# A change to a kernel

A Trainium2 kernel in raw Bass. Each change is traced through the code before it is run; then its result is given, and at the end why.

## The kernel

This version passes the check below. Parts that the changes do not touch are left out, as marked.

~~~python
from contextlib import ExitStack
import concourse.bass as bass
from concourse import mybir
ALU = mybir.AluOpType
ACT = mybir.ActivationFunctionType
F32 = mybir.dt.float32
F32R = mybir.dt.float32r
BF16 = mybir.dt.bfloat16
I32 = mybir.dt.int32
U32 = mybir.dt.uint32
U16 = mybir.dt.uint16
AX_X = mybir.AxisListType.X
P = 128
LN_EPS = 1e-5
ROUTER_EPS = 1e-8
CLAMP = 10000.0
def at_least(eng, sem, value):
    if not isinstance(value, int) or value > 0:
        eng.wait_ge(sem, value)
def pick(buf, t):
# ... lines 21 to 26 stand in the diff
    INNER = Wq.shape[1]
    DH = 64
    H = INNER // DH
    E = rwT.shape[1]
    FF2 = guT.shape[2]
    FF = FF2 // 2
    N = B * SEQ
    NT = N // P
    CK = CD // 2
    KD = D // P
    KF = FF // P
    HQ = 4
    UPT = H // HQ
    TPI, GPI = 4, 2
    UPI = UPT * TPI
    NI = NT // TPI
# ... lines 43 to 47 left out
    NBLK = -(-PW // P)
    LASTB = PW - (NBLK - 1) * P
    pieces = [(b, j) for b in range(NBLK) for j in range(HQ) if j * NKB < min((b + 1) * P, PW) and (j + 1) * NKB > b * P]
    blk_cols = [[k for k, pc in enumerate(pieces) if pc[0] == b] for b in range(NBLK)]
    VC = len(pieces) * DH
    REG = N + P
# ... lines 54 to 59 stand in the diff
        def sem(name):
            return ctx.enter_context(nc.semaphore(name))
# ... lines 62 to 91 stand in the diff
            wq_hi = asb("wq_hi", [P, KD, INNER], F32R)
            wq_lo = asb("wq_lo", [P, KD, INNER], F32R)
            wo_hi = asb("wo_hi", [P, INNER // P, D], F32R)
            wo_lo = asb("wo_lo", [P, INNER // P, D], F32R)
            k_hi = asb("k_hi", [P, H // 2, B, 2 * NKB], F32R)
# ... lines 97 to 100 left out
            xn = asb("xn", [P, 2, 2, D])
            xT_hi = asb("xT_hi", [P, KD, GT], F32R)
            xT_lo = asb("xT_lo", [P, KD, GT], F32R)
            with ExitStack() as early:
                wk = early.enter_context(nc.sbuf_tensor("wk", [CK, 2, INNER], F32))
                wq_raw = early.enter_context(nc.sbuf_tensor("wq_raw", [P, KD, INNER], F32))
            q_hi, q_lo = [None, None], [None, None]
# ... lines 108 to 113 stand in the diff
            rsum = asb("rsum", [P, H // 2])
            pT = [asb(f"pT{n}", [P, NBLK, P]) for n in range(2)]
            o_sb = asb("o_sb", [P, INNER])
            oT_hi = asb("oT_hi", [P, INNER // P, P], F32R)
            oT_lo = asb("oT_lo", [P, INNER // P, P], F32R)
# ... lines 119 to 126 left out
            lg = asb("lg", [P, TPI, E]); lmax = asb("lmax", [P, TPI]); lsh = asb("lsh", [P, TPI, E]); ex = asb("ex", [P, TPI, E])
            esum = asb("esum", [P, TPI]); erec = asb("erec", [P, TPI]); pr = [asb(f"pr{n}", [P, TPI, E]) for n in range(2)]
            gate = asb("gate", [P, 2, TPI]); pick1 = asb("pick1", [P, 2, TPI, E]); top = asb("top", [P, TPI, E]); topm = asb("topm", [P, TPI])
            chosen = asb("chosen", [P, TPI, E], BF16)
# ... lines 131 to 139 stand in the diff
            FIRST_BANK = [0, 1, 0, 1, 0]
            TURN, LOGIT, COUNT = 11, 12, 14
            LG0 = 2 * P
            def tile_at(i, n):
# ... lines 144 to 146 left out
            def _(sp):
                for b in range(B):
                    sp.dma_start(ctx_pad[:, b, :, P:P + NKB], ctxT[b].rearrange("(c p) k -> p c k", p=CK)).then_inc(s["ctx_in"], 16)
                sp.dma_start(wk[:, :, :], Wk.rearrange("(c p) n -> p c n", p=CK)).then_inc(s["wk_in"], 16)
                for n in (0, 2, 1, 3):
                    sp.dma_start(x1[:, 4 * n:4 * n + 4, :], x.rearrange("b (t p) d -> p (b t) d", p=P)[:, 4 * n:4 * n + 4, :]).then_inc(s["x_in"][n], 16)
                    if n == 0:
                        sp.dma_start(wq_raw[:, :, :], Wq.rearrange("(c p) n -> p c n", p=P)).then_inc(s["wq_in"], 16)
                        sp.dma_start(wv[:, :, :], Wv.rearrange("(c p) n -> p c n", p=CK)).then_inc(s["wv_in"], 16)
                for dst, src in ((gx, g_x), (gf, g_f), (bo_b, bo), (gamma_b, gamma), (beta_b, beta)):
                    sp.dma_start(dst[:, :], src.partition_broadcast(P)).then_inc(s["small_in"], 16)
                sp.dma_start(rw[:, :, :], rwT.rearrange("(c p) e -> p c e", p=P)).then_inc(s["small_in"], 16)
                sp.dma_start(wo_raw[:, :, :], Wo.rearrange("(c p) n -> p c n", p=P)).then_inc(s["wo_in"], 16)
                sp.wait_ge(s["zero"], 1)
                sp.dma_start(queue[DUMMY:DUMMY + P, :], zrow[:, :]).then_inc(s["zero_q"], 16)
                sp.dma_start(out[N:N + P, :], zrow[:, 0:D]).then_inc(s["zero_q"], 16)
                with sp.Fori(0, NI) as i:
                    sp.wait_ge(s["out0"], i + 1)
                    for b in range(B):
                        dst = out[bass.ds((b * (SEQ // P) + 2 * i) * P, 2 * P), :].rearrange("(t p) d -> p t d", p=P)
# ... lines 167 to 172 stand in the diff
                nc.gpsimd.memset(ctx_pad[:, :, :, P + NKB:], 0.0).then_inc(s["const"], 1)
                nc.gpsimd.memset(ident[:, :], 0.0)
                nc.gpsimd.memset(before[:, :], 1.0)
                nc.gpsimd.memset(ones[:, :], 1.0)
# ... lines 177 to 182 left out
                nc.gpsimd.drain()
                nc.gpsimd.affine_select(out=ident[:, :], in_=ident[:, :], compare_op=ALU.not_equal, fill=1.0,
                                        base=0, pattern=[[-1, P]], channel_multiplier=1)
                nc.gpsimd.affine_select(out=before[:, :], in_=before[:, :], compare_op=ALU.is_gt, fill=0.0,
# ... lines 187 to 193 stand in the diff
                    nc.gpsimd.tensor_tensor(vare[:, par, :], mv[:, par, :, 1], eps[:, 0:2], ALU.add)
                    nc.gpsimd.drain()
                    nc.gpsimd.tensor_tensor(rstd[:, par, :], vare[:, par, :], neg_half[:, 0:2], ALU.pow).then_inc(s["xrstd"], 1)
                rstd_step(0, 0)
                rstd_step(0, 1)
                pool.wait_ge(s["wq_in"], 16)
                for c in range(KD):
                    nc.gpsimd.tensor_copy(wq_hi[:, c, :], wq_raw[:, c, :]).then_inc(s["wq_hi"], 1)
                    pool.wait_ge(s["wq_hi"], c + 1)
                    nc.gpsimd.tensor_tensor(wq_lo[:, c, :], wq_raw[:, c, :], wq_hi[:, c, :].bitcast(F32), ALU.subtract).then_inc(s["wq_lo"], 1)
                pool.wait_ge(s["tanh"], 1)
                nc.gpsimd.tensor_scalar(bo_b[:, :], bo_b[:, :], tgx[:, 0:1], None, ALU.mult)
                nc.gpsimd.drain()
                def add_bias(i, gl):
                    pool.wait_ge(s["xn"], GPI * i + gl + 1)
# ... lines 209 to 211 left out
                    last.then_inc(s["xres"], 1)
# ... lines 213 to 215 left out
                for c in range(4):
                    part = slice(2 * c, 2 * c + 2)
                    nc.gpsimd.tensor_copy(wo_hi[:, part, :], wo_raw[:, part, :]).then_inc(s["wo_split"], 1)
                    pool.wait_ge(s["wo_split"], 2 * c + 1)
                    nc.gpsimd.tensor_tensor(wo_lo[:, part, :], wo_raw[:, part, :], wo_hi[:, part, :].bitcast(F32), ALU.subtract).then_inc(s["wo_split"], 1)
                def route_rstd(i, k):
                    pool.wait_ge(s[("stat1", "stat2")[k]], i)
                    nc.gpsimd.tensor_tensor(vare_b[:, k, :], mv_b[:, k, :, 1], eps[:, 0:TPI], ALU.add)
                    nc.gpsimd.drain()
                    nc.gpsimd.tensor_tensor(rstd_b[:, k, :], vare_b[:, k, :], neg_half[:, 0:TPI], ALU.pow).then_inc(s[("rs1", "rs2")[k]], 1)
# ... lines 226 to 281 left out
            def _(pe):
# ... lines 283 to 292 left out
                def group_job(g, par, k, banks, free):
                    at = M_BANK[banks[k]]
# ... lines 295 to 316 left out
                def scores(i, u):
                    par, w = (u // 8) % 2, u % 8
                    for hf in range(2):
# ... lines 320 to 323 left out
                        tok = ((u // UPT) % 2) * P
# ... lines 325 to 331 left out
                def transpose_probs(i, u):
# ... lines 333 to 336 left out
                    for b in range(NBLK):
                        rows = P if b < NBLK - 1 else LASTB
                        dst = (TA if b < 3 else TB)[0:rows, (b % 3) * P:(b % 3 + 1) * P]
# ... lines 340 to 343 left out
                def attend(i, u, waits=False):
# ... lines 345 to 351 left out
                    at = O_BANK[(u % UPT) // 2]
                    col0 = (u % 2) * HQ * DH
                    g = u % UPT
                    for b in range(NBLK):
                        rows = P if b < NBLK - 1 else LASTB
# ... lines 357 to 363 left out
                def transpose_out(i, u):
                    half = (u % UPT) // 2
# ... lines 366 to 418 left out
                def slot(i, u):
# ... lines 420 to 436 left out
                    if w in JOB_SLOT and not (last and u >= 8):
                        k = JOB_SLOT[w]
                        def free():
# ... lines 440 to 466 left out
                for b in range(B):
                    for m in range(len(pieces) // 2):
                        at = bank[2 + n % 4]
                        if n >= 4:
                            pe.wait_ge(s["vdone"], n - 3)
                        for a in range(2):
                            blk, j = pieces[2 * m + a]
                            lo = P + blk * P - j * NKB
# ... lines 475 to 498 left out
            def _(act):
# ... lines 500 to 502 left out
                for m in range(H // 2):
                    act.wait_ge(s["kp"], m + 1)
                    for a in range(2):
                        half = slice(a * DH, (a + 1) * DH)
# ... lines 507 to 509 left out
                def high_part(g, k, banks, par):
                    act.wait_ge(s["proj"][k], g + 1)
                    at = M_BANK[banks[k]]
# ... lines 513 to 529 left out
                def transposed_out(i, u):
                    half = (u % UPT) // 2
# ... lines 532 to 539 left out
                def slot(i, u):
                    first = isinstance(i, int) and i == 0
                    last = isinstance(i, int) and i == NI - 1
                    if not first and u == TURN + 1:
                        turned_features(i)
                    if not first and u == LOGIT + 2:
                        router_exp(i)
                    ahead = exps(i, u + 2) if not (last and u + 2 >= UPI) else iter(())
                    next(ahead, None)
                    act.wait_ge(s["ptA"], UPI * i + u + 1)
                    nc.scalar.copy(pT[u % 2][:, 0:3, :].rearrange("p b t -> p (b t)"), TA[:, 0:3 * P]).then_inc(s["ptA_sb"], 1)
                    if u % 2 == 0 and not (first and u < UPT):
                        transposed_out(i, u)
                    next(ahead, None)
                    w, g = u % 8, GPI * i + u // 8 + 1
                    if w in JOB_SLOT and not (last and u >= 8):
                        high_part(g, JOB_SLOT[w], JOB_BANK, (u // 8 + 1) % 2)
# ... lines 557 to 565 left out
                        slot(i, u)
                for u in range(UPI):
                    slot(NI - 1, u)
                transposed_out(NI, 0)
# ... lines 570 to 575 stand in the diff
                def then(ins):
                    v.drain()
                    return ins
                for k in (k_hi, k_lo):
                    nc.vector.memset(k[DH:P, :, :, 0:NKB].bitcast(F32), 0.0)
                    last = nc.vector.memset(k[0:DH, :, :, NKB:2 * NKB].bitcast(F32), 0.0)
                last.then_inc(s["k_zero"], 1)
                def token_stats(i, gl):
# ... lines 584 to 586 left out
                    nc.vector.drain()
                    for j in range(2):
                        last = nc.vector.bn_aggr(mv[:, par, j, :], stat6[:, par, j, :])
                    last.then_inc(s["xstat"], 1)
                def normalise(i, gl):
                    par = gl % 2
                    dve.wait_ge(s["xrstd"], GPI * i + gl + 1)
# ... lines 594 to 596 left out
                    last.then_inc(s["xn"], 1)
                def low_part(g, k, banks, par):
                    dve.wait_ge(s["proj_hi"][k], g + 1)
                    at = M_BANK[banks[k]]
# ... lines 601 to 615 left out
                def scale_out(i, u):
                    half = (u % UPT) // 2
# ... lines 618 to 626 left out
                def transposed_out(i, u):
                    half = (u % UPT) // 2
                    part = slice(4 * half, 4 * half + 4)
# ... lines 630 to 676 left out
                    v.tensor_copy(xfT[:, 4:8, :].rearrange("p c t -> p (c t)"), TB[:, :]).then_inc(s["xfT_sb"][1], 1)
# ... lines 678 to 730 left out
                def slot(i, u):
                    first = isinstance(i, int) and i == 0
                    last = isinstance(i, int) and i == NI - 1
                    if not first:
                        route_step_early(i, u)
                    ahead = maxima(i, u + 2) if not (last and u + 2 >= UPI) else iter(())
                    next(ahead, None)
                    if u % 2 == 1 and not (first and u < 2):
                        scale_out(i, u - 2)
                    dve.wait_ge(s["ptB"], UPI * i + u + 1)
                    nc.vector.tensor_copy(pT[u % 2][:, 3:5, :].rearrange("p b t -> p (b t)"), TB[:, 0:2 * P]).then_inc(s["ptB_sb"], 1)
                    if u % 2 == 0 and not (first and u < UPT):
                        transposed_out(i, u)
                    next(ahead, None)
                    w, g = u % 8, GPI * i + u // 8 + 1
                    if w in JOB_SLOT and not (last and u >= 8):
                        low_part(g, JOB_SLOT[w], JOB_BANK, (u // 8 + 1) % 2)
                    if w % UPT == UPT - 1 and not (first and u < UPT):
                        add_residual(i, u)
                        if u == 3:
                            block_stats(i, TPI - 1)
                        else:
                            block_stats(i + 1, u // UPT - 1)
                    if w == 3 and not last:
                        token_stats(i + 1, u // 8)
                    if w == 6 and not last:
                        normalise(i + 1, u // 8)
                    if not first:
                        route_step(i, u)
                        route_step_late(i, u)
# ... lines 761 to 765 left out
                for m in range(H // 2):
                    dve.wait_ge(s["k_hi"], m + 1)
                    for a in range(2):
                        half, keys = slice(a * DH, (a + 1) * DH), slice(a * NKB, (a + 1) * NKB)
# ... lines 770 to 779 left out
                for b in range(B):
                    for m in range(len(pieces) // 2):
                        dve.wait_ge(s["vp"], n + 1)
                        nc.vector.tensor_copy(vdiag[:, b, :, 2 * m * DH:(2 * m + 2) * DH],
                                              bank[2 + n % 4][:, :].rearrange("p (g c) -> p g c", g=H // HQ)).then_inc(s["vdone"], 1)
                        n += 1
                nc.vector.drain()
                nc.vector.memset(TB[96:P, P:2 * P], 0.0).then_inc(s["vdone"], 1)
                for n in range(4):
                    dve.wait_ge(s["x_in"][n], 16)
# ... lines 790 to 811 left out
                v.drain()
                dve.wait_ge(s["zero"], 1)
                then(v.tensor_tensor(padf[:, :], base_cnt[:, :], region0[:, 0, :], ALU.add))
                then(v.tensor_scalar(padf[:, :], padf[:, :], lane[:, 0:1], None, ALU.add))
                v.tensor_copy(pad[:, :], padf[:, :]).then_inc(s["pads"], 1)
# ... lines 817 to 1015 stand in the diff
    import numpy as _np
    import concourse.bacc as _bacc
    from concourse import mybir as _mybir
    from concourse.bass_utils import run_bass_kernel_spmd as _run
# ... lines 1020 to 1024 left out
    B, SEQ, D = laid['x'].shape
# ... lines 1026 to 1035 left out
~~~

## The check

Each version is built for the chip and then run in the instruction-level simulator with its race detector on. The run must end, and the outputs must be finite and agree with the reference within bounds. A version can fail by a data race, a semaphore race, a deadlock, NaN or inf, wrong values, a read of memory that it has not written, or a refusal by the build. The simulator fills memory that was never written with NaN and refuses most reads of bytes that still belong to an earlier tile. The race detector takes semaphore waits and drains, with what follows from them, as order. Queue order serves between TensorE's matmuls and transposes, except in the row-tile case below; on another engine it does not order a compute instruction's write after an earlier compute instruction's read, whatever the distance. It also counts as data races, when nothing orders them, two engines on one PSUM bank and 32-partition quadrant, reads included; two matmuls from different row tiles of one tiling mode into one bank and quadrant; and two Pool instructions in which different Q7 cores both read or both write the same 16 partitions, the cores being counted from each operand's start partition. A wait on an engine's compute instruction covers its earlier compute instructions. Most reads of SBUF or PSUM bytes last written under another tensor's name are refused, padding included.

## Change 1, to the kernel above

~~~diff
--- before.py
+++ after.py
@@ -21,6 +21,10 @@
     if isinstance(t, int):
         return buf[:, t, :]
     return buf[:, bass.ds(t, 1), :].rearrange("p a d -> p (a d)")
+def pick_cols(buf, t, col, n):
+    if isinstance(t, int):
+        return buf[:, t, col:col + n]
+    return buf[:, bass.ds(t, 1), col:col + n].rearrange("p a d -> p (a d)")
 def gated_xattn_moe(nc, x, ctxT, g_x, g_f, Wq, Wk, Wv, Wo, bo, gamma, beta, rwT, guT, dnT, out):
     B, SEQ, D = x.shape
     CD, NKB = ctxT.shape[1], ctxT.shape[2]
@@ -54,6 +58,10 @@
     MT = (2 * N - E) // P + E
     DUMMY = E * REG
     RW = D + 1
+    RT = 2 * N // P // E
+    LOOPS = MT // RT
+    CHUNK = KF * D
+    FIRST_CHUNKS = [(), (), (0, 1), (2,)]
     with ExitStack() as ctx:
         def sb(name, shape, dt=F32):
             return ctx.enter_context(nc.sbuf_tensor(name, shape, dt))
@@ -62,30 +70,56 @@
         bank = [ctx.enter_context(nc.psum_tensor(f"bank{n}", [P, 512], F32)) for n in range(8)]
         S_BANK, TA, TB, O_BANK, M_BANK = bank[0:2], bank[2], bank[3], bank[4:6], bank[6:8]
         queue = nc.dram_tensor("expert_queue", [E * REG + P, RW], F32)
-        ident = sb("ident", [P, P])
-        before = sb("before", [P, P], BF16)
-        ones = sb("ones", [P, P], BF16)
-        neg_half = sb("neg_half", [P, 8])
-        eps = sb("eps", [P, 8])
-        tie_rank = sb("tie_rank", [P, TPI, E])
-        region0 = sb("region0", [P, TPI, E])
-        token_no = sb("token_no", [P, NT], I32)
-        gx = sb("gx", [P, 1]); gf = sb("gf", [P, 1])
-        tgx = sb("tgx", [P, 1]); tgf = sb("tgf", [P, 1])
-        bo_b = sb("bo_b", [P, D]); gamma_b = sb("gamma_b", [P, D]); beta_b = sb("beta_b", [P, D])
-        rw = sb("rw", [P, KD, E])
-        table = sb("table", [P, 2, MT], U16)
-        x1 = sb("x1", [P, NT, D])
-        base_cnt = sb("base_cnt", [P, E])
         s = {}
         for name in ("const ctx_in wk_in wv_in wq_in wo_in small_in ffn_in tanh wq_hi wq_lo kp k_hi k_lo vp vdone "
                      "stat1 rs1 stat2 rs2 xin out0 out0_q xf0 xf xfT_ps logits lg_read lsh ex chosen pos_ps row_sb rows_q "
-                     "k_zero zero pads table zero_q wo_split "
+                     "k_zero zero pads order zero_q wo_split "
                      "ptA ptB ptA_sb ptB_sb pv y y_sb "
-                     "xstat xrstd xn xres").split():
+                     "xstat xrstd xn xres "
+                     "w_in w_hi w_lo eT_ps eT_hi eT_lo e_gate e_silu e_up e_hid e_hT_ps e_hT_hi e_hT_lo e_y e_ysb e_tok e_idx e_add").split():
             s[name] = sem("s_" + name)
-        for name, n in dict(xfT_sb=2, ot_hi=2, x_in=4, scores=2, smax=2, exp=2, o_sb=2, ot_ps=2, ot_sb=2, proj=5, proj_hi=5, proj_sb=5).items():
+        for name, n in dict(xq_in=2, xfT_sb=2, ot_hi=2, x_in=4, scores=2, smax=2, exp=2, o_sb=2, ot_ps=2, ot_sb=2, proj=5, proj_hi=5, proj_sb=5).items():
             s[name] = [sem(f"s_{name}{k}") for k in range(n)]
+        ident = sb("ident", [P, P])
+        gx = sb("gx", [P, 1]); gf = sb("gf", [P, 1])
+        tgx = sb("tgx", [P, 1]); tgf = sb("tgf", [P, 1])
+        table = sb("table", [P, 2, MT], U16)
+        order = sb("order", [P, E], U16)
+        with ExitStack() as fctx:
+            def fsb(name, shape, dt=F32):
+                return fctx.enter_context(nc.sbuf_tensor(name, shape, dt))
+            with ExitStack() as early:
+                gu_raw = early.enter_context(nc.sbuf_tensor("gu_raw", [P, E, KD * FF2], F32))
+                dn_raw = early.enter_context(nc.sbuf_tensor("dn_raw", [P, E, KF * D], F32))
+            gu_lo = fsb("gu_lo", [P, E, KD * FF2], F32R)
+            dn_lo = fsb("dn_lo", [P, E, KF * D], F32R)
+            gu_hi = fsb("gu_hi", [P, E, KD * FF2], F32R)
+            dn_hi = fsb("dn_hi", [P, E, KF * D], F32R)
+            xq = [fsb(f"xq{n}", [P, RW]) for n in range(2)]
+            tok = [fsb(f"tok{n}", [P, 1], U32) for n in range(2)]
+            to_row = fsb("to_row", [P, 1], U32); no_offset = fsb("no_offset", [P, 1], U32)
+            xqT_hi = fsb("xqT_hi", [P, KD, P], F32R)
+            xqT_lo = fsb("xqT_lo", [P, KD, P], F32R)
+            hid = [fsb(f"hid{n}", [P, FF]) for n in range(2)]
+            hidT_hi = fsb("hidT_hi", [P, KF, P], F32R)
+            hidT_lo = fsb("hidT_lo", [P, KF, P], F32R)
+            yq = [fsb(f"yq{n}", [P, D]) for n in range(2)]
+        G_BANK, U_BANK, XT_BANK, HT_BANK, Y_BANK = bank[0:2], bank[2:4], bank[4], bank[5], bank[6:8]
+        def load_weights(sp, rank):
+            e = sp.value_load(order[0:1, rank:rank + 1] if isinstance(rank, int) else order[0:1, bass.ds(rank, 1)], min_val=0, max_val=E - 1)
+            for src, raw in ((guT, gu_raw), (dnT, dn_raw)):
+                w = src[bass.ds(e, 1)].rearrange("a (c p) f -> p (a c) f", p=P)
+                sp.dma_start(pick(raw, rank).rearrange("p (c f) -> p c f", f=src.shape[2]), w).then_inc(s["w_in"], 16)
+        CHUNKS = [(gu_raw, gu_hi, gu_lo, 0), (gu_raw, gu_hi, gu_lo, CHUNK), (dn_raw, dn_hi, dn_lo, 0)]
+        def split_high(act, rank, n):
+            raw, hi, _, col = CHUNKS[n]
+            act.wait_ge(s["w_in"], 32 * (rank + 1))
+            nc.scalar.copy(pick_cols(hi, rank, col, CHUNK), pick_cols(raw, rank, col, CHUNK)).then_inc(s["w_hi"], 1)
+        def split_low(dve, rank, n):
+            raw, hi, lo, col = CHUNKS[n]
+            dve.wait_ge(s["w_hi"], len(CHUNKS) * rank + n + 1)
+            nc.vector.tensor_tensor(pick_cols(lo, rank, col, CHUNK), pick_cols(raw, rank, col, CHUNK),
+                                    pick_cols(hi, rank, col, CHUNK).bitcast(F32), ALU.subtract).then_inc(s["w_lo"], 1)
         with ExitStack() as actx:
             def asb(name, shape, dt=F32):
                 return actx.enter_context(nc.sbuf_tensor(name, shape, dt))
@@ -108,6 +142,17 @@
             for n in (1, 0):
                 q_hi[n] = asb(f"q_hi{n}", [P, H // 2, GT], F32R)
                 q_lo[n] = asb(f"q_lo{n}", [P, H // 2, GT], F32R)
+            before = asb("before", [P, P], BF16)
+            ones = asb("ones", [P, P], BF16)
+            neg_half = asb("neg_half", [P, 8])
+            eps = asb("eps", [P, 8])
+            tie_rank = asb("tie_rank", [P, TPI, E])
+            region0 = asb("region0", [P, TPI, E])
+            token_no = asb("token_no", [P, NT], I32)
+            bo_b = asb("bo_b", [P, D]); gamma_b = asb("gamma_b", [P, D]); beta_b = asb("beta_b", [P, D])
+            rw = asb("rw", [P, KD, E])
+            x1 = asb("x1", [P, NT, D])
+            base_cnt = asb("base_cnt", [P, E])
             nmax = asb("nmax", [P, 4, HQ])
             probs = [asb(f"probs{n}", [P, PW]) for n in range(4)]
             psum_row = asb("psum_row", [P, 2, H])
@@ -131,9 +176,11 @@
             pos = asb("pos", [P, TPI, E]); posm = asb("posm", [P, 2, TPI, E]); rowf = asb("rowf", [P, 2, TPI]); row = asb("row", [P, 2, TPI], U32)
             rows = asb("rows", [P, 2, TPI, RW])
             padf = asb("padf", [P, E]); pad = asb("pad", [P, E], U32); lane = asb("lane", [P, 1]); zrow = asb("zrow", [P, RW])
-            cnt1 = asb("cnt1", [P, E]); cnti = asb("cnti", [P, E], I32); tiles = asb("tiles", [P, E]); cum = asb("cum", [P, E]); one8 = asb("one8", [P, E])
-            slot_no = asb("slot_no", [P, MT]); past = asb("past", [P, MT, E]); pastt = asb("pastt", [P, MT, E])
-            ej = asb("ej", [P, MT]); sj = asb("sj", [P, MT]); rj = asb("rj", [P, MT])
+            cnt1 = asb("cnt1", [P, E]); cnti = asb("cnti", [P, E], I32); tiles = asb("tiles", [P, E]); key = asb("key", [P, E])
+            rank_e = asb("rank_e", [P, E]); order_f = asb("order_f", [P, E]); start = asb("start", [P, E]); end = asb("end", [P, E])
+            expert_no = asb("expert_no", [P, E]); ahead_of = asb("ahead_of", [P, E, E]); at_rank = asb("at_rank", [P, E, E])
+            slot_no = asb("slot_no", [P, MT]); past = asb("past", [P, MT, E]); within = asb("within", [P, MT, E])
+            rank_j = asb("rank_j", [P, MT]); row_j = asb("row_j", [P, MT]); none_left = asb("none_left", [P, MT])
             block = actx.enter_context(nc.Block())
             JOB_SLOT = {0: 0, 1: 1, 2: 2, 4: 3, 5: 4}
             JOB_BANK = [0, 1, 0, 0, 1]
@@ -167,6 +214,12 @@
                         sp.dma_start(dst, out0[:, 2 * b:2 * b + 2, :]).then_inc(s["out0_q"], 16)
                 sp.wait_ge(s["out0_q"], 32 * NI)
                 sp.wait_ge(s["zero_q"], 32)
+                sp.wait_ge(s["order"], 1)
+                sp.wait_ge(s["pos_ps"], NI)
+                for rank in range(2):
+                    if rank > 0:
+                        sp.wait_ge(s["w_in"], 32 * rank)
+                    load_weights(sp, rank)
             @block.gpsimd
             def _(pool):
                 nc.gpsimd.memset(ctx_pad[:, :, :, 0:P], 0.0)
@@ -187,7 +240,7 @@
                                         base=0, pattern=[[1, P]], channel_multiplier=-1).then_inc(s["const"], 1)
                 nc.gpsimd.iota(lane[:, :], [[0, 1]], base=0, channel_multiplier=1, allow_small_or_imprecise_dtypes=True)
                 nc.gpsimd.iota(slot_no[:, :], [[1, MT]], base=0, channel_multiplier=0, allow_small_or_imprecise_dtypes=True)
-                nc.gpsimd.memset(one8[:, :], 1.0)
+                nc.gpsimd.iota(expert_no[:, :], [[1, E]], base=0, channel_multiplier=0, allow_small_or_imprecise_dtypes=True)
                 def rstd_step(i, par):
                     g = GPI * i + par
                     pool.wait_ge(s["xstat"], g + 1)
@@ -570,6 +623,8 @@
                 transposed_out(NI, 2)
                 turned_features(NI)
                 router_exp(NI)
+                for n in range(len(CHUNKS)):
+                    split_high(act, 0, n)
             @block.vector
             def _(dve):
                 v = nc.vector
@@ -817,199 +872,246 @@
                 then(v.tensor_scalar(cnt1[:, :], base_cnt[:, :], float(P - 1), None, ALU.add))
                 then(v.tensor_copy(cnti[:, :], cnt1[:, :]))
                 then(v.tensor_scalar(cnti[:, :], cnti[:, :], P.bit_length() - 1, None, ALU.logical_shift_right))
-                then(v.tensor_copy(tiles[:, :], cnti[:, :]))
-                then(v.tensor_tensor_scan(cum[:, :], one8[:, :], tiles[:, :], 0.0, ALU.mult, ALU.add))
+                then(v.tensor_scalar(tiles[:, :], cnti[:, :], 1, None, ALU.max))
+                then(v.scalar_tensor_tensor(key[:, :], tiles[:, :], float(E), expert_no[:, :], ALU.mult, ALU.subtract))
+                by_expert = [P, E, E]
+                then(v.tensor_tensor(ahead_of[:, :, :], key[:, :].unsqueeze(1).to_broadcast(by_expert), key[:, :].unsqueeze(2).to_broadcast(by_expert), ALU.is_gt))
+                then(v.tensor_reduce(rank_e[:, :], ahead_of[:, :, :], AX_X, ALU.add))
+                then(v.tensor_tensor(at_rank[:, :, :], expert_no[:, :].unsqueeze(2).to_broadcast(by_expert), rank_e[:, :].unsqueeze(1).to_broadcast(by_expert), ALU.is_equal))
+                then(v.tensor_tensor(at_rank[:, :, :], at_rank[:, :, :], expert_no[:, :].unsqueeze(1).to_broadcast(by_expert), ALU.mult))
+                then(v.tensor_reduce(order_f[:, :], at_rank[:, :, :], AX_X, ALU.add))
+                v.tensor_copy(order[:, :], order_f[:, :]).then_inc(s["order"], 1)
+                then(v.tensor_tensor(ahead_of[:, :, :], ahead_of[:, :, :], tiles[:, :].unsqueeze(1).to_broadcast(by_expert), ALU.mult))
+                then(v.tensor_reduce(start[:, :], ahead_of[:, :, :], AX_X, ALU.add))
+                then(v.tensor_tensor(end[:, :], start[:, :], tiles[:, :], ALU.add))
                 by_slot = [P, MT, E]
-                then(v.tensor_tensor(past[:, :, :], slot_no[:, :].unsqueeze(2).to_broadcast(by_slot), cum[:, :].unsqueeze(1).to_broadcast(by_slot), ALU.is_ge))
-                then(v.tensor_reduce(ej[:, :], past[:, :, :], AX_X, ALU.add))
-                then(v.tensor_tensor(pastt[:, :, :], past[:, :, :], tiles[:, :].unsqueeze(1).to_broadcast(by_slot), ALU.mult))
-                then(v.tensor_reduce(sj[:, :], pastt[:, :, :], AX_X, ALU.add))
-                then(v.tensor_tensor(rj[:, :], slot_no[:, :], sj[:, :], ALU.subtract))
-                then(v.scalar_tensor_tensor(rj[:, :], ej[:, :], float(REG // P), rj[:, :], ALU.mult, ALU.add))
-                then(v.tensor_scalar(rj[:, :], rj[:, :], float(DUMMY // P), None, ALU.min))
-                then(v.tensor_scalar(ej[:, :], ej[:, :], float(E - 1), None, ALU.min))
-                v.tensor_copy(table[:, 0, :], ej[:, :])
-                v.tensor_copy(table[:, 1, :], rj[:, :]).then_inc(s["table"], 1)
-        with ExitStack() as fctx:
-            def fsb(name, shape, dt=F32):
-                return fctx.enter_context(nc.sbuf_tensor(name, shape, dt))
-            gu_w = fsb("gu_w", [P, E * KD, FF2])
-            dn_w = fsb("dn_w", [P, E * KF, D])
-            xq = [fsb(f"xq{n}", [P, RW]) for n in range(2)]
-            tok = [fsb(f"tok{n}", [P, 1], U32) for n in range(2)]
-            to_row = fsb("to_row", [P, 1], U32); no_offset = fsb("no_offset", [P, 1], U32)
-            xqT = [fsb(f"xqT{n}", [P, KD, P]) for n in range(2)]
-            act_g = [fsb(f"act_g{n}", [P, FF]) for n in range(2)]
-            hid = [fsb(f"hid{n}", [P, FF]) for n in range(2)]
-            hidT = fsb("hidT", [P, KF, P])
-            yq = [fsb(f"yq{n}", [P, D]) for n in range(2)]
-            for name in "guw_in dnw_in eT_ps eT_sb e_gate e_silu e_up e_hid e_hT_ps e_hT_sb e_y e_ysb e_tok e_idx".split():
-                s[name] = sem("s_" + name)
-            s["xq_in"] = [sem(f"s_xq_in{n}") for n in range(2)]
-            s["e_add"] = sem("s_e_add")
-            G_BANK, U_BANK, XT_BANK, HT_BANK, Y_BANK = bank[0:2], bank[2:4], bank[4], bank[5], bank[6]
-            LOOPS = (MT - 1) // 2
-            block = fctx.enter_context(nc.Block())
-            @block.sync
-            def _(sp):
-                for e in range(E):
-                    sp.dma_start(gu_w[:, e * KD:(e + 1) * KD, :], guT[e].rearrange("(c p) f -> p c f", p=P)).then_inc(s["guw_in"], 16)
-                    sp.dma_start(dn_w[:, e * KF:(e + 1) * KF, :], dnT[e].rearrange("(c p) d -> p c d", p=P)).then_inc(s["dnw_in"], 16)
-                def load(i, p, free=True):
-                    j = 2 * i + p
-                    r = sp.value_load(table[0:1, 1, bass.ds(j, 1)] if not isinstance(j, int) else table[0:1, 1, j:j + 1], min_val=0, max_val=DUMMY // P)
-                    if free:
-                        sp.wait_ge(s["eT_ps"], j - 1)
-                        sp.wait_ge(s["e_tok"], j - 1)
-                    sp.dma_start(xq[p][:, :], queue[bass.ds(r * P, P), :]).then_inc(s["xq_in"][p], 16)
-                load(0, 0, False)
-                load(0, 1, False)
-                with sp.Fori(1, LOOPS) as i:
-                    for p in range(2):
-                        load(i, p)
-                load(LOOPS, 0)
-            @block.gpsimd
-            def _(pool):
-                def tokens(i, p):
-                    j = 2 * i + p
-                    pool.wait_ge(s["xq_in"][p], 16 * (i + 1))
-                    at_least(pool, s["e_idx"], j - 1)
-                    nc.gpsimd.tensor_tensor(tok[p][:, :], xq[p][:, D:RW].bitcast(U32), no_offset[:, :], ALU.add).then_inc(s["e_tok"], 1)
-                def scatter_add(i, p):
-                    j = 2 * i + p
-                    pool.wait_ge(s["e_ysb"], j + 1)
-                    pool.wait_ge(s["e_tok"], j + 1)
-                    at_least(pool, s["e_add"], 16 * j)
-                    nc.gpsimd.tensor_tensor(to_row[:, :], tok[p][:, :], no_offset[:, :], ALU.add).then_inc(s["e_idx"], 1)
-                    nc.gpsimd.drain()
-                    nc.gpsimd.indirect_dma_start(out[:, :], bass.IndirectOffsetOnAxis(to_row[:, 0:1], 0), yq[p][:, :], None,
-                                                 compute_op=ALU.add).then_inc(s["e_add"], 16)
-                nc.gpsimd.memset(no_offset[:, :], 0)
+                slots = slot_no[:, :].unsqueeze(2).to_broadcast(by_slot)
+                v.tensor_tensor(past[:, :, :], slots, end[:, :].unsqueeze(1).to_broadcast(by_slot), ALU.is_ge)
+                then(v.tensor_tensor(within[:, :, :], slots, start[:, :].unsqueeze(1).to_broadcast(by_slot), ALU.is_ge))
+                v.tensor_reduce(rank_j[:, :], past[:, :, :], AX_X, ALU.add)
+                then(v.tensor_tensor(within[:, :, :], within[:, :, :], past[:, :, :], ALU.subtract))
+                then(v.scalar_tensor_tensor(start[:, :], expert_no[:, :], -float(REG // P), start[:, :], ALU.mult, ALU.add))
+                then(v.tensor_tensor(past[:, :, :], slots, start[:, :].unsqueeze(1).to_broadcast(by_slot), ALU.subtract))
+                then(v.tensor_tensor(past[:, :, :], past[:, :, :], within[:, :, :], ALU.mult))
+                then(v.tensor_reduce(row_j[:, :], past[:, :, :], AX_X, ALU.add))
+                then(v.tensor_scalar(none_left[:, :], rank_j[:, :], float(E), float(DUMMY // P), ALU.is_ge, ALU.mult))
+                then(v.tensor_tensor(row_j[:, :], row_j[:, :], none_left[:, :], ALU.add))
+                then(v.tensor_scalar(rank_j[:, :], rank_j[:, :], float(E - 1), None, ALU.min))
+                v.tensor_copy(table[:, 0, :], rank_j[:, :])
+                v.tensor_copy(table[:, 1, :], row_j[:, :])
+                for n in range(len(CHUNKS)):
+                    split_low(dve, 0, n)
+        block = ctx.enter_context(nc.Block())
+        @block.sync
+        def _(sp):
+            def load(i, p, free=True):
+                j = RT * i + p
+                r = sp.value_load(table[0:1, 1, bass.ds(j, 1)] if not isinstance(j, int) else table[0:1, 1, j:j + 1], min_val=0, max_val=DUMMY // P)
+                if free:
+                    sp.wait_ge(s["eT_ps"], j - 1)
+                    sp.wait_ge(s["e_tok"], j - 1)
+                sp.dma_start(xq[p % 2][:, :], queue[bass.ds(r * P, P), :]).then_inc(s["xq_in"][p % 2], 16)
+            def slot(i, p):
+                load(i + (p + 2) // RT, (p + 2) % RT)
+                if p == 1:
+                    sp.wait_ge(s["w_in"], 32 * (i + 2))
+                    load_weights(sp, i + 2)
+            load(0, 0, False)
+            load(0, 1, False)
+            for p in range(RT):
+                slot(0, p)
+            with sp.Fori(1, E - 2) as i:
+                for p in range(RT):
+                    slot(i, p)
+            with sp.Fori(E - 2, LOOPS) as i:
+                for p in range(RT):
+                    load(i + (p + 2) // RT, (p + 2) % RT)
+            for j in range(RT * LOOPS + 2, MT):
+                load(*divmod(j, RT))
+        @block.gpsimd
+        def _(pool):
+            def tokens(i, p):
+                j = RT * i + p
+                pool.wait_ge(s["xq_in"][p % 2], 16 * ((RT // 2) * i + p // 2 + 1))
+                at_least(pool, s["e_idx"], j - 1)
+                nc.gpsimd.tensor_tensor(tok[p % 2][:, :], xq[p % 2][:, D:RW].bitcast(U32), no_offset[:, :], ALU.add).then_inc(s["e_tok"], 1)
+            def scatter_add(i, p):
+                j = RT * i + p
+                pool.wait_ge(s["e_ysb"], j + 1)
+                pool.wait_ge(s["e_tok"], j + 1)
+                at_least(pool, s["e_add"], 16 * j)
+                nc.gpsimd.tensor_tensor(to_row[:, :], tok[p % 2][:, :], no_offset[:, :], ALU.add).then_inc(s["e_idx"], 1)
                 nc.gpsimd.drain()
-                tokens(0, 0)
-                tokens(0, 1)
-                scatter_add(0, 0)
-                with pool.Fori(1, LOOPS) as i:
-                    tokens(i, 0)
-                    scatter_add(i - 1, 1)
-                    tokens(i, 1)
-                    scatter_add(i, 0)
-                tokens(LOOPS, 0)
-                scatter_add(LOOPS - 1, 1)
-                scatter_add(LOOPS, 0)
-                pool.wait_ge(s["e_add"], 16 * MT)
-            @block.tensor
-            def _(pe):
-                pe.wait_ge(s["guw_in"], 16 * E)
-                pe.wait_ge(s["dnw_in"], 16 * E)
-                def transpose_rows(i, p):
-                    j = 2 * i + p
-                    pe.wait_ge(s["xq_in"][p], 16 * (i + 1))
-                    at_least(pe, s["eT_sb"], j)
-                    for c in range(KD):
-                        last = nc.tensor.transpose(XT_BANK[:, c * P:(c + 1) * P], xq[p][:, c * P:(c + 1) * P], ident[:, :])
-                    last.then_inc(s["eT_ps"], 1)
-                def expert_of(j):
-                    return pe.value_load(table[0:1, 0, bass.ds(j, 1)] if not isinstance(j, int) else table[0:1, 0, j:j + 1], min_val=0, max_val=E - 1)
-                def up(i, p, e, half, at, done, free):
-                    j = 2 * i + p
-                    pe.wait_ge(s["eT_sb"], j + 1)
-                    at_least(pe, s[free], j - 1)
-                    for c in range(KD):
-                        w = gu_w[:, bass.ds(e * KD + c, 1), half * FF:(half + 1) * FF].rearrange("p a f -> p (a f)")
-                        last = nc.tensor.matmul(at[p][:, :], xqT[p][:, c, :], w, start=(c == 0), stop=(c == KD - 1))
-                    last.then_inc(s[done], 1)
-                def transpose_hidden(i, p):
-                    j = 2 * i + p
-                    pe.wait_ge(s["e_hid"], j + 1)
-                    at_least(pe, s["e_hT_sb"], j)
-                    for c in range(KF):
-                        last = nc.tensor.transpose(HT_BANK[:, c * P:(c + 1) * P], hid[p][:, c * P:(c + 1) * P], ident[:, :])
-                    last.then_inc(s["e_hT_ps"], 1)
-                def down(i, p, e):
-                    j = 2 * i + p
-                    pe.wait_ge(s["e_hT_sb"], j + 1)
-                    at_least(pe, s["e_ysb"], j)
-                    for c in range(KF):
-                        w = dn_w[:, bass.ds(e * KF + c, 1), :].rearrange("p a d -> p (a d)")
-                        last = nc.tensor.matmul(Y_BANK[:, 0:D], hidT[:, c, :], w, start=(c == 0), stop=(c == KF - 1))
-                    last.then_inc(s["e_y"], 1)
-                def slot(i, p, more=True):
-                    e = expert_of(2 * i + p)
-                    before_it = (i - 1 + p, 1 - p)
-                    behind = not (isinstance(i, int) and i == 0 and p == 0)
-                    if more:
-                        transpose_rows(i + p, 1 - p)
-                    up(i, p, e, 0, G_BANK, "e_gate", "e_silu")
-                    if behind:
-                        transpose_hidden(*before_it)
-                    up(i, p, e, 1, U_BANK, "e_up", "e_hid")
-                    if behind:
-                        down(*before_it, expert_of(2 * i + p - 1))
-                transpose_rows(0, 0)
-                slot(0, 0)
-                slot(0, 1)
-                with pe.Fori(1, LOOPS) as i:
-                    slot(i, 0)
-                    slot(i, 1)
-                slot(LOOPS, 0, more=False)
-                transpose_hidden(LOOPS, 0)
-                down(LOOPS, 0, expert_of(2 * LOOPS))
-            @block.scalar
-            def _(act):
-                def rows_T(i, p):
-                    j = 2 * i + p
-                    act.wait_ge(s["eT_ps"], j + 1)
-                    nc.scalar.copy(xqT[p][:, :, :].rearrange("p c t -> p (c t)"), XT_BANK[:, 0:KD * P]).then_inc(s["eT_sb"], 1)
-                def silu(i, p):
-                    j = 2 * i + p
-                    act.wait_ge(s["e_gate"], j + 1)
-                    at_least(act, s["e_hid"], j - 1)
-                    nc.scalar.activation(act_g[p][:, :], G_BANK[p][:, :], ACT.Silu).then_inc(s["e_silu"], 1)
-                def scaled(i, p):
-                    j = 2 * i + p
-                    act.wait_ge(s["e_y"], j + 1)
-                    at_least(act, s["e_add"], 16 * (j - 1))
-                    nc.scalar.activation(yq[p][:, :], Y_BANK[:, 0:D], ACT.Copy, scale=tgf[:, 0:1]).then_inc(s["e_ysb"], 1)
-                rows_T(0, 0)
-                rows_T(0, 1)
-                silu(0, 0)
-                rows_T(1, 0)
-                silu(0, 1)
-                scaled(0, 0)
-                with act.Fori(1, LOOPS) as i:
-                    rows_T(i, 1)
-                    silu(i, 0)
-                    scaled(i - 1, 1)
-                    rows_T(i + 1, 0)
-                    silu(i, 1)
-                    scaled(i, 0)
-                silu(LOOPS, 0)
-                scaled(LOOPS - 1, 1)
-                scaled(LOOPS, 0)
-            @block.vector
-            def _(dve):
-                def gated(i, p):
-                    j = 2 * i + p
-                    dve.wait_ge(s["e_silu"], j + 1)
-                    dve.wait_ge(s["e_up"], j + 1)
-                    nc.vector.tensor_tensor(hid[p][:, :], act_g[p][:, :], U_BANK[p][:, :], ALU.mult).then_inc(s["e_hid"], 1)
-                def hidden_T(i, p):
-                    j = 2 * i + p
-                    dve.wait_ge(s["e_hT_ps"], j + 1)
-                    at_least(dve, s["e_y"], j)
-                    nc.vector.tensor_copy(hidT[:, :, :].rearrange("p c t -> p (c t)"), HT_BANK[:, :]).then_inc(s["e_hT_sb"], 1)
-                gated(0, 0)
-                hidden_T(0, 0)
-                gated(0, 1)
-                with dve.Fori(1, LOOPS) as i:
-                    hidden_T(i - 1, 1)
-                    gated(i, 0)
-                    hidden_T(i, 0)
-                    gated(i, 1)
-                hidden_T(LOOPS - 1, 1)
-                gated(LOOPS, 0)
-                hidden_T(LOOPS, 0)
+                nc.gpsimd.indirect_dma_start(out[:, :], bass.IndirectOffsetOnAxis(to_row[:, 0:1], 0), yq[p % 2][:, :], None,
+                                             compute_op=ALU.add).then_inc(s["e_add"], 16)
+            def slot(i, p):
+                if not (isinstance(i, int) and RT * i + p + 1 >= MT):
+                    tokens(i + (p + 1) // RT, (p + 1) % RT)
+                scatter_add(i, p)
+            nc.gpsimd.memset(no_offset[:, :], 0)
+            nc.gpsimd.drain()
+            tokens(0, 0)
+            for p in range(RT):
+                slot(0, p)
+            with pool.Fori(1, LOOPS) as i:
+                for p in range(RT):
+                    slot(i, p)
+            for j in range(RT * LOOPS, MT):
+                slot(*divmod(j, RT))
+            pool.wait_ge(s["e_add"], 16 * MT)
+        @block.tensor
+        def _(pe):
+            def transpose_rows(i, p):
+                j = RT * i + p
+                pe.wait_ge(s["xq_in"][p % 2], 16 * ((RT // 2) * i + p // 2 + 1))
+                at_least(pe, s["eT_lo"], j)
+                for c in range(KD):
+                    last = nc.tensor.transpose(XT_BANK[:, c * P:(c + 1) * P], xq[p % 2][:, c * P:(c + 1) * P], ident[:, :])
+                last.then_inc(s["eT_ps"], 1)
+            def rank_of(i, p):
+                j = RT * i + p
+                return pe.value_load(table[0:1, 0, bass.ds(j, 1)] if not isinstance(j, int) else table[0:1, 0, j:j + 1], min_val=0, max_val=E - 1)
+            def weights(part, rank, col, n):
+                return part[:, bass.ds(rank, 1), col:col + n].rearrange("p a f -> p (a f)")
+            def up(i, p, rank, half, at, done, free):
+                j = RT * i + p
+                pe.wait_ge(s["eT_lo"], j + 1)
+                at_least(pe, s[free], j - 1)
+                n = 0
+                for c in range(KD):
+                    for rows, w in ((xqT_hi, gu_hi), (xqT_lo, gu_hi), (xqT_hi, gu_lo)):
+                        last = nc.tensor.matmul(at[p % 2][:, :], rows[:, c, :], weights(w, rank, c * FF2 + half * FF, FF),
+                                                start=(n == 0), stop=(n == 3 * KD - 1))
+                        n += 1
+                last.then_inc(s[done], 1)
+            def transpose_hidden(i, p):
+                j = RT * i + p
+                pe.wait_ge(s["e_hid"], j + 1)
+                at_least(pe, s["e_hT_lo"], j)
+                for c in range(KF):
+                    last = nc.tensor.transpose(HT_BANK[:, c * P:(c + 1) * P], hid[p % 2][:, c * P:(c + 1) * P], ident[:, :])
+                last.then_inc(s["e_hT_ps"], 1)
+            def down(i, p, rank):
+                j = RT * i + p
+                pe.wait_ge(s["e_hT_lo"], j + 1)
+                at_least(pe, s["e_ysb"], j - 1)
+                n = 0
+                for c in range(KF):
+                    for h, w in ((hidT_hi, dn_hi), (hidT_lo, dn_hi), (hidT_hi, dn_lo)):
+                        last = nc.tensor.matmul(Y_BANK[p % 2][:, 0:D], h[:, c, :], weights(w, rank, c * D, D),
+                                                start=(n == 0), stop=(n == 3 * KF - 1))
+                        n += 1
+                last.then_inc(s["e_y"], 1)
+            def slot(i, p, behind=True, more=True, new_rank=True):
+                rank = rank_of(i, p)
+                tile_before = (i - 1, RT - 1) if p == 0 else (i, p - 1)
+                if p == 0 and new_rank:
+                    pe.wait_ge(s["w_lo"], len(CHUNKS) * (i + 1))
+                if more:
+                    transpose_rows(i + (p + 1) // RT, (p + 1) % RT)
+                if behind:
+                    transpose_hidden(*tile_before)
+                up(i, p, rank, 0, G_BANK, "e_gate", "e_silu")
+                up(i, p, rank, 1, U_BANK, "e_up", "e_hid")
+                if behind:
+                    down(*tile_before, rank_of(*tile_before))
+            transpose_rows(0, 0)
+            for p in range(RT):
+                slot(0, p, behind=(p > 0))
+            with pe.Fori(1, E) as i:
+                for p in range(RT):
+                    slot(i, p)
+            with pe.Fori(E, LOOPS) as i:
+                for p in range(RT):
+                    slot(i, p, new_rank=False)
+            for j in range(RT * LOOPS, MT):
+                slot(*divmod(j, RT), new_rank=False, more=(j < MT - 1))
+            last_tile = divmod(MT - 1, RT)
+            transpose_hidden(*last_tile)
+            down(*last_tile, rank_of(*last_tile))
+        @block.scalar
+        def _(act):
+            def rows_T(i, p):
+                j = RT * i + p
+                act.wait_ge(s["eT_ps"], j + 1)
+                at_least(act, s["e_up"], j)
+                nc.scalar.copy(xqT_hi[:, :, :].rearrange("p c t -> p (c t)"), XT_BANK[:, 0:KD * P]).then_inc(s["eT_hi"], 1)
+            def silu(i, p):
+                j = RT * i + p
+                act.wait_ge(s["e_gate"], j + 1)
+                at_least(act, s["e_hT_ps"], j - 1)
+                nc.scalar.activation(hid[p % 2][:, :], G_BANK[p % 2][:, :], ACT.Silu).then_inc(s["e_silu"], 1)
+            def hidden_T(i, p):
+                j = RT * i + p
+                act.wait_ge(s["e_hT_ps"], j + 1)
+                at_least(act, s["e_y"], j)
+                nc.scalar.copy(hidT_hi[:, :, :].rearrange("p c t -> p (c t)"), HT_BANK[:, :]).then_inc(s["e_hT_hi"], 1)
+            def scaled(i, p):
+                j = RT * i + p
+                act.wait_ge(s["e_y"], j + 1)
+                at_least(act, s["e_add"], 16 * (j - 1))
+                nc.scalar.activation(yq[p % 2][:, :], Y_BANK[p % 2][:, 0:D], ACT.Copy, scale=tgf[:, 0:1]).then_inc(s["e_ysb"], 1)
+            def slot(i, p, chunks=(), behind=True, more=True):
+                tile_before = (i - 1, RT - 1) if p == 0 else (i, p - 1)
+                if behind:
+                    hidden_T(*tile_before)
+                for n in chunks:
+                    split_high(act, i + 1, n)
+                silu(i, p)
+                if more:
+                    rows_T(i + (p + 1) // RT, (p + 1) % RT)
+                if behind:
+                    scaled(*tile_before)
+            rows_T(0, 0)
+            for p in range(RT):
+                slot(0, p, FIRST_CHUNKS[p], behind=(p > 0))
+            with act.Fori(1, E - 1) as i:
+                for p in range(RT):
+                    slot(i, p, (p,) if p < len(CHUNKS) else ())
+            with act.Fori(E - 1, LOOPS) as i:
+                for p in range(RT):
+                    slot(i, p)
+            for j in range(RT * LOOPS, MT):
+                slot(*divmod(j, RT), more=(j < MT - 1))
+            hidden_T(*divmod(MT - 1, RT))
+            scaled(*divmod(MT - 1, RT))
+        @block.vector
+        def _(dve):
+            def rows_T(i, p):
+                j = RT * i + p
+                dve.wait_ge(s["eT_hi"], j + 1)
+                nc.vector.tensor_tensor(xqT_lo[:, :, :].rearrange("p c t -> p (c t)"), XT_BANK[:, 0:KD * P],
+                                        xqT_hi[:, :, :].rearrange("p c t -> p (c t)").bitcast(F32), ALU.subtract).then_inc(s["eT_lo"], 1)
+            def gated(i, p):
+                j = RT * i + p
+                dve.wait_ge(s["e_silu"], j + 1)
+                dve.wait_ge(s["e_up"], j + 1)
+                nc.vector.tensor_tensor(hid[p % 2][:, :], hid[p % 2][:, :], U_BANK[p % 2][:, :], ALU.mult).then_inc(s["e_hid"], 1)
+            def hidden_T(i, p):
+                j = RT * i + p
+                dve.wait_ge(s["e_hT_hi"], j + 1)
+                nc.vector.tensor_tensor(hidT_lo[:, :, :].rearrange("p c t -> p (c t)"), HT_BANK[:, :],
+                                        hidT_hi[:, :, :].rearrange("p c t -> p (c t)").bitcast(F32), ALU.subtract).then_inc(s["e_hT_lo"], 1)
+            def slot(i, p, chunks=(), behind=True, more=True):
+                if behind:
+                    hidden_T(*((i - 1, RT - 1) if p == 0 else (i, p - 1)))
+                for n in chunks:
+                    split_low(dve, i + 1, n)
+                gated(i, p)
+                if more:
+                    rows_T(i + (p + 1) // RT, (p + 1) % RT)
+            rows_T(0, 0)
+            for p in range(RT):
+                slot(0, p, FIRST_CHUNKS[p], behind=(p > 0))
+            with dve.Fori(1, E - 1) as i:
+                for p in range(RT):
+                    slot(i, p, (p,) if p < len(CHUNKS) else ())
+            with dve.Fori(E - 1, LOOPS) as i:
+                for p in range(RT):
+                    slot(i, p)
+            for j in range(RT * LOOPS, MT):
+                slot(*divmod(j, RT), more=(j < MT - 1))
+            hidden_T(*divmod(MT - 1, RT))
 _INS = ['x', 'ctxT', 'g_xattn', 'g_ffn', 'L0_xattn_Wq', 'L0_xattn_Wk', 'L0_xattn_Wv', 'L0_xattn_Wo', 'L0_xattn_bo',
         'L0_ffn_ln_gamma', 'L0_ffn_ln_beta', 'router_wT', 'gate_up_wT', 'down_wT']
 def kernel(**inputs):
~~~

### Trace

1. Hunks in order.
- Hunk 1 adds `pick_cols`.
- Hunk 2 adds `RT`, `LOOPS`, `CHUNK`, `FIRST_CHUNKS`.
- Hunk 3 moves all semaphores to the top and keeps `ident`, gates, `table`, `order` in `ctx`. It opens and closes `fctx`, holding `gu_raw`/`dn_raw` (freed at once), `gu_lo`, `dn_lo`, `gu_hi`, `dn_hi`, `xq`, `tok`, `xqT_*`, `hid`, `hidT_*`, `yq`. It defines `load_weights`, `split_high`, `split_low`; `Y_BANK` becomes `bank[6:8]`.
- Hunks 4 and 5 move constants, `x1` and `base_cnt` into `actx` and add ranking tensors.
- Hunk 6: SP loads ranks 0 and 1 at the end of the attention block after `order` and `pos_ps`.
- Hunk 7: `expert_no` iota replaces `one8`.
- Hunk 8: ACT splits rank 0 at its tail.
- Hunk 9: DVE ranks experts, builds `table`, splits rank 0; the expert block is rewritten with hi/lo F32R matmuls.

2. Sizes. The x load covers 4 × 4 tiles, so NT = 16, N = 2048, NI = 4. `Y_BANK[:, 0:D]` and four transposes into `XT_BANK` give D = 512, KD = 4. `HT_BANK[:, :]` gives KF = 4, FF = 512, FF2 = 1024. `CHUNK` = 2048, and gu is two chunks of it.

3. What is E? It is not printed. The old `gu_w` plus `dn_w` take E × 24 KiB per partition, and E = 8 gives 192 KiB plus `x1` at 32 KiB, beyond about 208 KiB usable. So E = 4 is inferred; `one8` is only a name. Then RT = 8, MT = 4092 // 128 + 4 = 35, LOOPS = 4, with tail tiles 32 to 34. `slot(0, p, FIRST_CHUNKS[p], ...)` runs p over `range(RT)` = 0..7, while `FIRST_CHUNKS` has four entries. With E = 4 the index p = 4 fails at build.

4. That count disagrees with the new constant, so step 2 is tested again. The old code copies `xfT[:, 4:8, :]` from all 512 columns of `TB`, and `wo_hi` has eight chunks with INNER = 1024. `xfT` thus has at least eight slices of 128, which fits two tiles of KD = 4 or four tiles of KD = 2. `LG0 = 2 * P` and TPI = 4 favour D = 256, KD = 2, since four tiles are routed per iteration. Step 2 used upper bounds as equalities. `up` writes `at[p][:, :]`, 512 columns, so FF = 512 and KF = 4 hold. With KD = 2: gu row = 2048 elements, dn row = 1024, `CHUNK` = 1024, still two chunks plus one. The old weights are then E × 12 KiB, so E = 8 fits (96 KiB). The old `LOOPS = (MT - 1) // 2` wants MT odd: E = 8 gives 4088 // 128 + 8 = 39. Corrected: D = 256, E = 8, RT = 4, MT = 39, LOOPS = 9, tail 36 to 38. `FIRST_CHUNKS` has four entries, matching RT, and step 3 is withdrawn.

5. Space and layout, bytes per partition from the base of `fctx`. `gu_lo` 0–65536, `dn_lo` 65536–98304, `gu_hi` 98304–163840, `dn_hi` 163840–196608. The rest: `xq` about 2.1 KiB, `xqT` 2, `hid` 4, `hidT` 4, `yq` 2, under 15 KiB; `ident` and tables about 1 KiB. In bytes: 196608 + 2056 + 16 + 2048 + 4096 + 4096 + 2048 + 512 + 188 = 211668, against about 212992 usable. It fits by roughly 1.3 KiB before padding. `gu_raw` sits over `gu_lo`, `dn_raw` over `dn_lo`, with the same shapes.

6. Aliasing in place. `split_low` reads `raw` and writes `lo` on exactly the same bytes, each chunk once. The DMA writes under `gu_raw`, and ACT and DVE read under it; PE reads under `gu_lo` after DVE writes. Chunks are disjoint, so each read meets its own name.

7. Aliasing with attention tensors. `actx` reuses the same addresses. The rank 0 and 1 DMAs write bytes 0–16384 (`wq_hi`, `wq_lo`, 8 KiB each) and 65536–73728 (past `wo_hi`, `wo_lo` at 16–32 KiB and `k_hi`; the allocations there are left out). They wait on `sp.wait_ge(s["pos_ps"], NI)`, a PE count that covers earlier PE reads. `split_high` writes `gu_hi` at 98304–106496 and `dn_hi` at 163840–167936 while the attention block is still open. It is ordered only by `w_in`, hence by `order` (DVE tail) and `pos_ps`. Pool's last row scatters from `rows` and `pad`, and DVE's later use of `past`, `within`, are not covered by that chain. `out0` is covered by `out0_q`. Whether `dn_hi` rank 0 overlays `rows` or `zrow` depends on allocations that are left out. Moving `x1` and the constants behind the q buffers is consistent with placing live tensors elsewhere, but the offsets cannot be summed.

8. Weight semaphore. Each rank adds 2 × 16 to `w_in`. Rank r + 1 is issued only after `wait_ge(w_in, 32*(r+1))`: hunk 6 for rank 1, and `32 * (i + 2)` before rank i + 2 for i = 0..5, ranks 2 to 7. Only two DMAs are in flight, and every wait is at their joint total. ACT waits at 32, 64, … 256, all boundaries.

9. Weight readiness. Tiles are at least one per expert, sorted descending, summing to at least 32. PE waits `w_lo >= 3(i+1)` at tile 4i. Can a tile in loop i have rank above i? Rank r starts after the r largest experts; with descending counts and total at least 32 over 8, the top r hold at least 4r, so rank ≤ i. The total of 32 assumes two distinct picks per token, as MT does. Rank i + 1 is split in loop i: `(0,1),(2,)` in loop 0, p = 0..2 in `Fori(1, 7)`, ending at rank 7, total 24, PE's last wait at i = 7.

10. Deadlock. PE slot j: transpose_rows(j+1) waits `eT_lo >= j+1`; transpose_hidden(j−1) waits `e_hid >= j`; up(j); down(j−1). ACT slot j: hidden_T(j−1), split, silu(j), rows_T(j+1) waiting `e_up >= j+1`, scaled(j−1). DVE slot j: hidden_T(j−1), split, gated(j), rows_T(j+1). `eT_lo` j+1 comes in DVE slot j−1 after up(j−1), already issued. SP issues rank i + 2 at slot (i,1) after load of tile 4i+3, needing `eT_ps >= 4i+2`, ahead of ACT's need in loop i + 1. No cycle.

11. Buffers. `XT_BANK` is rewritten after `eT_lo`, which follows `eT_hi`, so ACT and DVE reads are serial. `xqT_hi` is rewritten after `e_up >= j`, and DVE's earlier read is covered since up(j−1) waited `eT_lo`. `hid` written by silu(j) waits `e_hT_ps >= j-1`, whose transpose waited `e_hid`. `hidT` waits `e_y >= j`. `Y_BANK` waits `e_ysb >= j-1`. `xq_in` counts 16(2i + p//2 + 1) match parity loads 0..38.

12. DVE tail. `order` is written after drains; the next op rewrites `ahead_of`, whose reduce was drained. `tensor_reduce(rank_j, past)` has no own drain, but the following `then` drains before `past` is rewritten. `tensor_scalar(tiles, cnti, 1, max)` reads int32 after a drain. `expert_no` from Pool is read after `dve.wait_ge(s["zero"], 1)`, whose increment is left out. An empty expert's tile is filled by the pad rows at `base_cnt`, 128 lanes. `table` is read only in the next block.

13. Weighing. Counts, cycles and buffer reuse close on printed lines. Open risks are the thin space margin of step 5 and the overlay writes of step 7. The riskiest new access is the early weight DMA and split over attention memory, closed for PE and DVE readers by `sp.wait_ge(s["order"], 1)` and `sp.wait_ge(s["pos_ps"], NI)`. No fault is certain on the printed lines; a pass is forecast, with a race or space refusal next.

Verdict before the run: it passes the check (chance of passing: 57 in 100).

### Result

The version passed the check.

## Why change 1 passed

A near version read memory that it had not written, or went out of bounds:

~~~text
RuntimeError: Attempt to read data for sbuf tensor w_lo (id: 14) accessed memory that's potentially conflicting with
  - w_raw (line 94, 
~~~

From that version to this one (the hunks that bear on the fault; 8 others are left out):

~~~diff
--- before.py
+++ after.py
@@ -92,7 +90,10 @@
                 return fctx.enter_context(nc.sbuf_tensor(name, shape, dt))
             with ExitStack() as early:
-                w_raw = early.enter_context(nc.sbuf_tensor("w_raw", [P, E, WCOLS], F32))
-            w_lo = fsb("w_lo", [P, E, WCOLS], F32R)
-            w_hi = fsb("w_hi", [P, E, WCOLS], F32R)
+                gu_raw = early.enter_context(nc.sbuf_tensor("gu_raw", [P, E, KD * FF2], F32))
+                dn_raw = early.enter_context(nc.sbuf_tensor("dn_raw", [P, E, KF * D], F32))
+            gu_lo = fsb("gu_lo", [P, E, KD * FF2], F32R)
+            dn_lo = fsb("dn_lo", [P, E, KF * D], F32R)
+            gu_hi = fsb("gu_hi", [P, E, KD * FF2], F32R)
+            dn_hi = fsb("dn_hi", [P, E, KF * D], F32R)
             xq = [fsb(f"xq{n}", [P, RW]) for n in range(2)]
             tok = [fsb(f"tok{n}", [P, 1], U32) for n in range(2)]
@@ -107,15 +108,17 @@
         def load_weights(sp, rank):
             e = sp.value_load(order[0:1, rank:rank + 1] if isinstance(rank, int) else order[0:1, bass.ds(rank, 1)], min_val=0, max_val=E - 1)
-            for src, col, n in ((guT, 0, KD * FF2), (dnT, KD * FF2, KF * D)):
+            for src, raw in ((guT, gu_raw), (dnT, dn_raw)):
                 w = src[bass.ds(e, 1)].rearrange("a (c p) f -> p (a c) f", p=P)
-                dst = pick_cols(w_raw, rank, col, n)
-                sp.dma_start(dst.rearrange("p (c f) -> p c f", f=src.shape[2]), w).then_inc(s["w_in"], 16)
-        def split_high(act, rank, chunk):
+                sp.dma_start(pick(raw, rank).rearrange("p (c f) -> p c f", f=src.shape[2]), w).then_inc(s["w_in"], 16)
+        CHUNKS = [(gu_raw, gu_hi, gu_lo, 0), (gu_raw, gu_hi, gu_lo, CHUNK), (dn_raw, dn_hi, dn_lo, 0)]
+        def split_high(act, rank, n):
+            raw, hi, _, col = CHUNKS[n]
             act.wait_ge(s["w_in"], 32 * (rank + 1))
-            nc.scalar.copy(pick_cols(w_hi, rank, chunk * CHUNK, CHUNK), pick_cols(w_lo, rank, chunk * CHUNK, CHUNK).bitcast(F32)).then_inc(s["w_hi"], 1)
-        def split_low(dve, rank, chunk):
-            dve.wait_ge(s["w_hi"], WCH * rank + chunk + 1)
-            nc.vector.tensor_tensor(pick_cols(w_lo, rank, chunk * CHUNK, CHUNK), pick_cols(w_lo, rank, chunk * CHUNK, CHUNK).bitcast(F32),
-                                    pick_cols(w_hi, rank, chunk * CHUNK, CHUNK).bitcast(F32), ALU.subtract).then_inc(s["w_lo"], 1)
+            nc.scalar.copy(pick_cols(hi, rank, col, CHUNK), pick_cols(raw, rank, col, CHUNK)).then_inc(s["w_hi"], 1)
+        def split_low(dve, rank, n):
+            raw, hi, lo, col = CHUNKS[n]
+            dve.wait_ge(s["w_hi"], len(CHUNKS) * rank + n + 1)
+            nc.vector.tensor_tensor(pick_cols(lo, rank, col, CHUNK), pick_cols(raw, rank, col, CHUNK),
+                                    pick_cols(hi, rank, col, CHUNK).bitcast(F32), ALU.subtract).then_inc(s["w_lo"], 1)
         with ExitStack() as actx:
             def asb(name, shape, dt=F32):
~~~

The place most likely to break is the overlay of raw and low weights. `gu_raw` and `dn_raw` are allocated inside `with ExitStack() as early:` and freed, and `gu_lo` and `dn_lo` follow with the same shapes, so they likely share bytes. The check's rule decides the case: most reads of SBUF or PSUM bytes last written under another tensor's name are refused.

The load writes `pick(raw, rank)`. Both `split_high` and `split_low` read `pick_cols(raw, rank, col, CHUNK)`, the name that wrote the bytes. Only then does DVE write `pick_cols(lo, rank, col, CHUNK)`. PE reads `gu_lo` and `dn_lo` after `pe.wait_ge(s["w_lo"], len(CHUNKS) * (i + 1))`, so those reads also meet their own name.

The near version loaded into `w_raw` but read the result as `pick_cols(w_lo, rank, chunk * CHUNK, CHUNK).bitcast(F32)`, before any write under `w_lo`. The message names that pair: a read of `w_lo` conflicting with `w_raw`. It gives no instruction. The first such read is likely the ACT copy in `split_high` for rank 0, since `split_low` waits on `w_hi`.

That read was ordered by `act.wait_ge(s["w_in"], 32 * (rank + 1))`, so on a chip it would likely have fetched the loaded weights if the addresses coincide (not run). The simulator pass settles nothing about the chip.

The trace in hindsight. The forecast was right. Step 6 decided it: the DMA writes under `raw`, and both splits read under it. Step 2's "D = 512, KD = 4" and step 3's "E = 4" were false; with four `FIRST_CHUNKS` entries, RT = 4 and E = 8 at N = 2048, as step 4 inferred, with D = 256. What followed from those values fell with them: step 2's `CHUNK` = 2048 is 1024, and step 3's RT = 8, MT = 35, LOOPS = 4 are 4, 39 and 9. Step 4's argument from odd MT does not separate E = 8 from E = 4, which gives 35, also odd. Steps 2, 4, 7 and 12 rested on unprinted shapes or left-out lines, step 9 on an assumed two picks per token. Step 13 overstated in calling the overlay closed for DVE readers: the wait on `order` covers DVE only up to the copy into `order`, and the later work on `ahead_of`, `start`, `past` and `within` lies outside it, as step 7 noted for `past` and `within`. The result settles the space margin of step 5 and, for the simulator, the overlay race of step 7.

To carry over. When a change places a result tensor over a freed staging tensor and splits data in place, check that every read uses the name that last wrote those bytes: the staging name after the load, the result name only after its own write.
